# A change to a kernel

A Trainium2 kernel in raw Bass. Each change is traced through the code before it is run; then its result is given, and at the end why.

## The inputs

The reference program's inputs, by name, type and shape:

~~~text
x: float32 [64, 128, 256]
ctx_768: float32 [64, 128, 192]
L0_xattn_Wq: float32 [256, 1024]
L0_xattn_Wkv: float32 [192, 2048]
L0_xattn_Wproj: float32 [1024, 256]
L0_xattn_bproj: float32 [256]
L0_ffn_gate_w: float32 [8, 256]
L0_ffn_expert_w: float32 [8, 256, 256]
L0_ffn_expert_b: float32 [8, 256]
L0_ffn_combine_w: float32 [256, 256]
~~~

## The kernel

This version passes the check below. Parts that the changes do not touch are left out, as marked.

~~~python
from contextlib import ExitStack
import concourse.bass as bass
from concourse import mybir
P = 128
F32 = mybir.dt.float32
F32R = mybir.dt.float32r
U32 = mybir.dt.uint32
I32 = mybir.dt.int32
ALU = mybir.AluOpType
ACT = mybir.ActivationFunctionType
AX_X = mybir.AxisListType.X
HALF = 64
HEAD_PAIRS = 8
SLOTS = HEAD_PAIRS
EPS = 1e-5
ROUND = 8388608.0
CHUNKS = (8, 8, 7, 6, 3)
RING = 3
BANKS = 3
ATTENTION_JOBS = {
    1: [("value", 2, 0)],
    2: [("value", 3, 0)],
# ... lines 23 to 28 left out
KINDS = ("value", "turn_x", "turn_x1", "gate", "rank", "turn_block", "expert", "turn_mixed", "combine")
def per(kind):
    return 4 if kind == "value" else 1
def wait(eng, sem, count):
    if count > 0:
        eng.wait_ge(sem, count)
class Plan:
    def __init__(self, pairs):
# ... lines 37 to 41 left out
        self.turn, self.gather, self.mix = {}, {}, {}
        at = free = 0
        for c, end in enumerate(self.ends):
            at = max(at, SLOTS * (end + 1) + 6)
            for b in range(self.blocks[c]):
                self.turn[at] = (c, b, self.first[c] + b)
                at += 1
            free = max(free, at + 4)
            for m in range(end - CHUNKS[c], end):
                if m >= 2:
                    free = max(free, sorted(self.mix)[m - 2])
                for k in range(4):
                    while len(self.gather.get(free, [])) >= self.room(free, pairs):
                        free += 1
                    self.gather.setdefault(free, []).append((m, k))
                self.mix[max(free + 2, max(self.mix, default=0) + 2)] = m
                free += 1
        self.last = max(max(self.turn) + 4, max(self.mix) + 4)
# ... lines 60 to 74 left out
            self.jobs_at[s, "early"], self.jobs_at[s, "mid"], self.jobs_at[s, "late"] = early, mid, late
            order += early + mid + late
        self.place = {job: n for n, job in enumerate(order)}
        self.order = order
    def room(self, s, pairs):
        i, u = s // SLOTS, s % SLOTS
        return 4 if i > pairs + 1 else 1 if u < 4 else 2
    def bank(self, kind, k):
        return self.place[kind, k] % BANKS
    def before_in_bank(self, kind, k):
        n = self.place[kind, k] - BANKS
        return self.order[n] if n >= 0 else None
def xattn_moe_kernel(nc, x, ctxT, wq, wkv, wkv_rest, wproj, bproj, gateT, expertT, expert_b, combineT, out):
    pairs = x.shape[0] // (2 * P)
    C = x.shape[1]
    D = wq.shape[1]
    E = gateT.shape[1]
    N2 = 2 * P
    plan = Plan(pairs)
    REGION = x.shape[0] + P * (len(CHUNKS) + 1)
    REGIONS = E + 1
    ROWS = REGIONS * REGION
    x_pairs = x.rearrange("(j t p) c -> j p t c", t=2, p=P)
    out_pairs = out.rearrange("(j t p) c -> j p t c", t=2, p=P)
    x1_kept = nc.dram_tensor("x1_kept", [pairs * 2 * P, C], F32, kind="Internal").ap()
    x1_pairs = x1_kept.rearrange("(j t p) c -> j p t c", t=2, p=P)
    sorted_x = nc.dram_tensor("sorted_x", [ROWS, C], F32, kind="Internal").ap()
    sorted_y = [nc.dram_tensor(f"sorted_y{c}", [n * P, C], F32, kind="Internal").ap() for c, n in enumerate(plan.blocks)]
    expert_table = nc.dram_tensor("expert_table", [REGIONS * P, 4 * C], F32, kind="Internal").ap()
    bias_table = nc.dram_tensor("bias_table", [(REGIONS + 1) * 2, C], F32, kind="Internal").ap()
    with ExitStack() as stack:
        def sb(name, shape, dt=F32):
            return stack.enter_context(nc.sbuf_tensor(name, shape, dt))
        def sem(name):
            return stack.enter_context(nc.semaphore(name))
        def hilo(name, shape):
            return [sb(name + "_hi", shape, F32R), sb(name + "_lo", shape, F32R)]
# ... lines 112 to 119 left out
        ident = sb("ident", [P, P])
# ... lines 121 to 151 left out
        taken = [0]
        def carve(n, rows):
            at = taken[0]
            taken[0] = at + rows * n
            assert taken[0] <= 8 * D
            piece = flat_stage[:, at:at + rows * n]
            return piece if rows == 1 else piece.rearrange("p (r n) -> p r n", r=rows)
        got = [carve(C, 4) for _ in range(2)]
        x1_back = [carve(2 * C, 1) for _ in range(2)]
        mixed = [carve(C, 2) for _ in range(2)]
        x_block = [carve(C, 1) for _ in range(RING)]
        y_block = [carve(C, 1) for _ in range(RING)]
        th = [carve(C, 1) for _ in range(2)]
        assert taken[0] == 6 * D
        o_full = carve(P, 2)
        xb = carve(C, 2)
        chosen = carve(E, 4 * max(CHUNKS))
        shifts = carve(E, 4 * max(CHUNKS))
        y_row = carve(4 * max(CHUNKS), 1)
        stats = [sb(f"stats{n}", [P, 2, 6]) for n in (1, 2)]
# ... lines 172 to 190 left out
        top_w = sb("top_w", [P, pairs, 4])
# ... lines 192 to 205 left out
        qk_ps = stack.enter_context(nc.psum_tensor("qk_ps", [P, 512], F32))
        s_ps = stack.enter_context(nc.psum_tensor("s_ps", [P, 512], F32))
        pT_ps = stack.enter_context(nc.psum_tensor("pT_ps", [P, 512], F32))
        o_ps = stack.enter_context(nc.psum_tensor("o_ps", [P, 512], F32))
        proj_ps = stack.enter_context(nc.psum_tensor("proj_ps", [P, 512], F32))
        gen_ps = [stack.enter_context(nc.psum_tensor(f"gen_ps{b}", [P, 512], F32)) for b in range(BANKS)]
# ... lines 212 to 226 left out
        gathered = [sem(f"gathered{b}") for b in range(2)]
# ... lines 228 to 235 left out
        made = {k: sem("made_" + k) for k in KINDS}
# ... lines 237 to 242 left out
        o_hi, o_lo, xn_done, xn2_done = (sem(n) for n in ("o_hi", "o_lo", "xn_done", "xn2_done"))
        bn_done = [sem(f"bn_done{n}") for n in (1, 2)]
        mv_done = [sem(f"mv_done{n}") for n in (1, 2)]
        top_done, route_step, top_w_done, hot_done, rows_done, blocks_done = (
            sem(n) for n in ("top_done", "route_step", "top_w_done", "hot_done", "rows_done", "blocks_done"))
        ctx_rest = sem("ctx_rest")
        ctx_lo, probs_done, weighted, mixed_done = (
            sem(n) for n in ("ctx_lo", "probs_done", "weighted", "mixed_done"))
        eps_done = [sem(f"eps_done{n}") for n in (1, 2)]
        rstd_done = [sem(f"rstd_done{n}") for n in (1, 2)]
        block = stack.enter_context(nc.Block())
        def exists(j):
            return 0 <= j < pairs
        def slots():
            for s in range(-SLOTS, plan.last + 1):
                yield s, s // SLOTS, s % SLOTS
        def blocks_in_ring(r, n):
            return (n - r + RING - 1) // RING
        WEIGHTS = [
# ... lines 262 to 270 left out
        SPLIT = [
# ... lines 272 to 279 left out
        BY_VECTOR, EXPERTS_FROM, COMBINE_SPLIT = 3, 4, len(SPLIT) - 1
        QSCALE = float(HALF) ** -0.5
        @block.sync
        def _(sp):
            def load_x(j):
                wait(sp, made["turn_x"], j)
                sp.dma_start(x_raw[:, :, :], x_pairs[j]).then_inc(x_in, 16)
            def load_ctx(j):
                wait(sp, ctx_hi, j)
                wait(sp, ctx_lo, j)
                wait(sp, ctx_rest, j)
                sp.dma_start(c_raw[:, :, :], ctxT[j].rearrange("p (a n) -> p a n", a=2)).then_inc(c_in, 16)
            def spread_keys(j, p):
                n = j * HEAD_PAIRS + p
                sp.wait_ge(qk_lo, n + 1)
                wait(sp, s_made, n - 1)
                if n < 2:
                    sp.wait_ge(zeroed, 2)
                for h in range(2):
                    rows = slice(h * HALF, (h + 1) * HALF)
                    sp.dma_start(k_s[p % 2][rows, :, h, :].bitcast(F32),
                                 qk_s[p % 2][rows, :, N2:].bitcast(F32)).then_inc(k_in[p % 2], 16)
            def clear_after(c):
                sp.wait_ge(clear_ready, c + 1)
                for e in range(E):
                    row = sp.value_load(clear_at[0:1, c, e:e + 1], min_val=0, max_val=ROWS - P)
                    sp.dma_start(sorted_x[bass.ds(row, P), :], zero_rows[:, :]).then_inc(cleared, 16)
            def load_weights(n):
                if n >= 4:
                    sp.wait_ge(w_lo_dve, n - 3)
                of, to = WEIGHTS[n]
                sp.dma_start(to, of).then_inc(w_in[n], 16)
            def keep_expert(e):
                sp.wait_ge(w_lo_pool, 2 + e)
                of = w_block[e % RING][:, :, :].bitcast(F32).rearrange("p a n -> p (a n)")
                sp.dma_start(expert_table[e * P:(e + 1) * P, :], of).then_inc(table_stored[e % RING], 16)
                if e == E - 1:
                    sp.dma_start(expert_table[E * P:(E + 1) * P, :], of).then_inc(table_stored[e % RING], 16)
            def keep_bias():
                sp.wait_ge(ebias_lo, 1)
                of_expert = bias_table.rearrange("(e h) c -> e h c", h=2)
                for h in range(2):
                    of = bias_s[h][:, :].bitcast(F32)
                    sp.dma_start(of_expert[0:E, h, :], of[0:E, :]).then_inc(bias_stored, 16)
                    sp.dma_start(of_expert[E:E + 1, h, :], of[0:1, :]).then_inc(bias_stored, 16)
                    sp.dma_start(of_expert[E + 1:E + 2, h, :], of[E:E + 1, :]).then_inc(bias_stored, 16)
                sp.wait_ge(bias_stored, 96)
                sp.wait_ge(zeroed, 2)
                sp.dma_start(pbias[0:2, :].bitcast(F32), bias_table[2 * (E + 1):2 * (E + 2), :]).then_inc(bias_in, 16)
            def load_block(c, b, n):
# ... lines 330 to 340 left out
                if n == 0:
                    sp.wait_ge(bias_stored, 96)
                    sp.wait_ge(dump_cleared, 16)
                wait(sp, made["turn_block"], n - RING + 1)
                row = sp.value_load(blocks[b:b + 1, c, 0:1], min_val=0, max_val=ROWS - P)
                sp.dma_start(x_block[r], sorted_x[bass.ds(row, P), :]).then_inc(x_block_in[r], 16)
                wait(sp, made["expert"], n - RING + 1)
                e = sp.value_load(blocks[b:b + 1, c, 1:2], min_val=0, max_val=E)
                sp.dma_start(w_block[r][:, :, :].bitcast(F32).rearrange("p a n -> p (a n)"),
# ... lines 350 to 352 left out
            def store_block(c, b, n):
                sp.wait_ge(drained["expert"], n + 1)
                sp.dma_start(sorted_y[c][b * P:(b + 1) * P, :], y_block[n % RING]).then_inc(y_stored[n % RING], 16)
# ... lines 356 to 361 left out
            sp.dma_start(bias_raw[E:E + 1, :], bproj.rearrange("(e c) -> e c", c=C)).then_inc(ebias_in, 16)
            for n in range(4, 7):
                load_weights(n)
            load_ctx(1)
            load_x(1)
            for s, i, u in slots():
                if u == 3 and exists(i):
                    wait(sp, x1_done, i)
                    if i == 0:
                        sp.wait_ge(w_lo_pool, 1)
                    sp.dma_start(xb, x_pairs[i]).then_inc(xres_in, 16)
                if u == 3 and exists(i - 1):
                    sp.wait_ge(x1_done, i)
                    sp.dma_start(x1_pairs[i - 1], x1[:, :, :]).then_inc(x1_saved, 16)
                if exists(i) and u + 1 < SLOTS:
                    spread_keys(i, u + 1)
                if exists(i + 1) and u + 1 == SLOTS:
                    spread_keys(i + 1, 0)
                if u == 5 and i >= 0 and exists(i + 2):
                    load_ctx(i + 2)
                    load_x(i + 2)
                if i == 0:
                    if u == 0:
                        keep_bias()
                    keep_expert(u)
                if i == 1 and u == 0:
                    sp.wait_ge(zero_ready, 1)
                    sp.dma_start(sorted_x[E * REGION:E * REGION + max(plan.blocks) * P, :].rearrange("(b p) c -> p b c", p=P),
                                 zero_rows[:, :].unsqueeze(1).broadcast_to([P, max(plan.blocks), C])).then_inc(dump_cleared, 16)
                if u == 0 and i - 1 in plan.ends:
                    clear_after(plan.ends.index(i - 1))
# ... lines 393 to 407 left out
            for b in range(2):
                sp.wait_ge(out_stored[b], 16 * (pairs // 2))
        @block.tensor
        def _(pe):
            def products(out_ap, terms, start=True, stop=True, skip=False):
                for n, (l, r) in enumerate(terms):
                    mm = pe.matmul(out_ap, l, r, start=start and n == 0, stop=stop and n == len(terms) - 1,
                                   skip_group_check=skip)
                return mm
            def three(lhs, rhs, pick_l, pick_r):
                return [(pick_l(lhs[a]), pick_r(rhs[b])) for a, b in ((0, 0), (0, 1), (1, 0))]
# ... lines 419 to 435 left out
            def scores(j, p):
                pe.wait_ge(k_in[p % 2], 32 * ((j * HEAD_PAIRS + p) // 2 + 1))
                wait(pe, exp_done, j * HEAD_PAIRS + p)
                for t in range(2):
                    mm = products(s_ps[:, t * N2:(t + 1) * N2].rearrange("p (h n) -> p h n", h=2), three(
                        (0, 1), (0, 1), lambda part: qk_s[p % 2][:, part, t * P:(t + 1) * P],
                        lambda part: k_s[p % 2][:, part, :, t * P:(t + 1) * P]))
                mm.then_inc(s_made, 1)
            def turn_probs(j, p):
                pe.wait_ge(probs_done, j * HEAD_PAIRS + p + 1)
                wait(pe, pT_lo, j * HEAD_PAIRS + p)
                for k in range(4):
                    mm = pe.transpose(pT_ps[:, k * P:(k + 1) * P], probs[p % 2][:, k, :], ident[:, :])
                mm.then_inc(pT_made, 1)
            def attend(j, p):
                pe.wait_ge(pT_lo, j * HEAD_PAIRS + p + 1)
                if p % 4 == 0:
                    pe.wait_ge(drained["value"], 4 * j + 2 * (p // 4) + 2)
                wait(pe, o_out, j * HEAD_PAIRS + p)
                for t in range(2):
                    mm = products(o_ps[:, t * N2:(t + 1) * N2], three(
                        v_s, pT_s, lambda v: v[:, t, p * P:(p + 1) * P], lambda q: q[:, t * N2:(t + 1) * N2]))
                mm.then_inc(o_made, 1)
            def project(j, p):
                pe.wait_ge(o_lo, j * HEAD_PAIRS + p + 1)
                if p == 0:
                    wait(pe, x1_done, j)
                    if j == 0:
                        pe.wait_ge(w_lo_pool, 1)
                if j == 0 and p == HEAD_PAIRS - 1:
                    pe.wait_ge(bias_in, 16)
                    pe.wait_ge(const_r, 2)
                for t in range(2):
                    terms = three(o_s[p % 2], wproj_s, lambda o: o[:, t, :], lambda w: w[:, p, :])
                    if p == HEAD_PAIRS - 1:
                        terms.append((ones_s[:, :], pbias[:, :]))
                    mm = products(proj_ps[:, t * C:(t + 1) * C], terms,
                        start=p == 0 and t == 0, stop=p == HEAD_PAIRS - 1, skip=True)
                mm.then_inc(proj_made, 1)
            def value(n, bank):
                j, c, t = n // 4, n % 4 // 2, n % 2
                pe.wait_ge(ctx_lo, j + 1)
                pe.wait_ge(ctx_rest, j + 1)
                if n == 0:
# ... lines 480 to 482 left out
                rows = slice(t * P, (t + 1) * P)
                cols = slice(D + c * 512, D + (c + 1) * 512)
                return products(bank[:, :], [
                    (hi[:, 0, rows], wkv0_s[0][:, cols]), (lo[:, rows], wkv0_s[0][:, cols]),
                    (hi[:, 0, rows], wkv0_s[1][:, cols]),
                    (hi[:, 1, rows], wkvr_s[0][:, cols]), (hi[:, 1, rows], wkvr_s[1][:, cols])])
            def turn(src, bank):
                for t in range(2):
                    for a in range(2):
                        mm = pe.transpose(bank[:, a * N2 + t * P:a * N2 + (t + 1) * P],
                                          src[:, t, a * P:(a + 1) * P], ident[:, :])
                return mm
            def gate(j, bank):
                pe.wait_ge(drained["turn_x1"], j + 1)
                if j == 0:
                    pe.wait_ge(gate_w_ready, 2)
                for t in range(2):
                    mm = products(bank[:, t * 2 * E:(t + 1) * 2 * E], [
                        (part[:, a, t * P:(t + 1) * P], wgate[:, a, :]) for a in range(2) for part in x1T])
                return mm
            def rank(j, bank):
                pe.wait_ge(hot_done, j + 1)
                if j == 0:
                    pe.wait_ge(const_r, 2)
                pe.matmul(bank[:, 0:2 * E], before_s[:, :], hot[:, 0:2, :].rearrange("p t e -> p (t e)"),
                          start=True, stop=False, skip_group_check=True)
                return pe.matmul(bank[:, E:3 * E].rearrange("p (t e) -> p t e", t=2), ones_s[:, :], hot[:, 0:3:2, :],
                                 start=False, stop=True, skip_group_check=True)
            def turn_block(n, bank):
                pe.wait_ge(x_block_in[n % RING], 16 * (n // RING + 1))
                for a in range(2):
                    mm = pe.transpose(bank[:, a * P:(a + 1) * P], x_block[n % RING][:, a * P:(a + 1) * P], ident[:, :])
                return mm
            def expert(n, bank):
                pe.wait_ge(drained["turn_block"], n + 1)
                pe.wait_ge(w_block_in[n % RING], 16 * (n // RING + 1))
                pe.wait_ge(b_block_in[n % RING], 16 * (n // RING + 1))
                xs, w = xbT[n % 2], w_block[n % RING]
                terms = []
                for a in range(2):
                    terms += three(xs, (w[:, a, :], w[:, 2 + a, :]), lambda y: y[:, a, :], lambda part: part)
                terms.append((ones_s[:, :], b_block[n % RING][:, :]))
                return products(bank[:, 0:C], terms)
            def combine(m, bank):
                pe.wait_ge(drained["turn_mixed"], m + 1)
                if m == 0:
                    pe.wait_ge(w_lo_pool, COMBINE_SPLIT - BY_VECTOR + 1)
                for t in range(2):
                    terms = []
                    for a in range(2):
                        terms += three(mT_s, wcomb_s, lambda y: y[:, a, t * P:(t + 1) * P], lambda w: w[:, a, :])
                    mm = products(bank[:, t * C:(t + 1) * C], terms)
                return mm
            def general(s, position):
                for kind, n in plan.jobs_at[s, position]:
                    if (before := plan.before_in_bank(kind, n)) is not None:
                        pe.wait_ge(drained[before[0]], before[1] + 1)
                    bank = gen_ps[plan.bank(kind, n)]
                    if kind == "value":
                        mm = value(n, bank)
                    elif kind == "turn_x":
                        pe.wait_ge(xn_done, n + 1)
                        mm = turn(x_raw, bank)
                    elif kind == "turn_x1":
                        pe.wait_ge(xn2_done, n + 1)
                        mm = turn(xn2[n % 2], bank)
                    elif kind == "gate":
                        mm = gate(n, bank)
                    elif kind == "rank":
                        mm = rank(n, bank)
                    elif kind == "turn_block":
                        mm = turn_block(n, bank)
                    elif kind == "expert":
                        mm = expert(n, bank)
                    elif kind == "turn_mixed":
                        pe.wait_ge(mixed_done, n + 1)
                        mm = turn(mixed[n % 2], bank)
                    else:
                        mm = combine(n, bank)
                    mm.then_inc(made[kind], 1)
            pe.wait_ge(const_b, 2)
            for s, i, u in slots():
                now, before, nxt = exists(i), exists(i - 1), exists(i + 1)
                if now:
                    scores(i, u)
                if u == 0 and before:
                    turn_probs(i - 1, 7)
                if u > 0 and now:
                    turn_probs(i, u - 1)
                general(s, "early")
                if u < 6 and now:
                    queries_keys(i, u + 2)
                if u >= 6 and nxt:
                    queries_keys(i + 1, u - 6)
                general(s, "mid")
                if u < 2 and before:
                    project(i - 1, 6 + u)
                if u >= 2 and now:
                    project(i, u - 2)
                if u == 0 and before:
                    attend(i - 1, 7)
                if u > 0 and now:
                    attend(i, u - 1)
                general(s, "late")
        @block.scalar
        def _(act):
            def split_hi(sem_in, count, pieces, done):
                act.wait_ge(sem_in, count)
                for to, of in pieces:
                    last = act.copy(to, of)
                last.then_inc(done, 1)
            def weight_hi(n):
                raw, hi, _ = SPLIT[n]
# ... lines 596 to 602 left out
                else:
                    act.wait_ge(w_in[6], 16)
                act.activation(hi, raw, ACT.Copy, scale=QSCALE if n == 0 else 1.0).then_inc(w_hi, 1)
            def keys_values_ctx(j):
                act.wait_ge(c_in, (j + 1) * 16)
                wait(act, made["value"], 4 * (j - 2) + 4)
                wait(act, qk_made, (j - 2) * HEAD_PAIRS + 8)
                act.copy(cT[j % 2][0][:, :, :], c_raw[:, :, :]).then_inc(ctx_hi, 1)
            def exps(j, p):
                n = j * HEAD_PAIRS + p
                act.wait_ge(max_done, n + 1)
                wait(act, pT_made, n - 1)
                for k in range(4):
                    last = act.activation(probs[p % 2][:, k, :], s_ps[:, k * P:(k + 1) * P], ACT.Exp,
                                          bias=neg_max[p % 2][:, k:k + 1])
                last.then_inc(exp_done, 1)
            def qk(j, p):
                n = j * HEAD_PAIRS + p
                wait(act, s_made, n - 1)
                split_hi(qk_made, n + 1, [(qk_s[p % 2][:, 0, :], qk_ps[:, :])], qk_hi)
            def pT(j, p):
                n = j * HEAD_PAIRS + p
                wait(act, o_made, n)
                split_hi(pT_made, n + 1, [(pT_s[0][:, :], pT_ps[:, :])], pT_hi)
            def attended(j, p):
                n = j * HEAD_PAIRS + p
                wait(act, o_lo, n)
                if n == 0:
                    act.wait_ge(w_lo_pool, 1)
                bank = o_ps[:, :].rearrange("p (t n) -> p t n", t=2)
                split_hi(o_made, n + 1, [(o_full[0:HALF, :, :], bank[0:HALF, :, 0:P]),
                                         (o_full[HALF:P, :, :], bank[HALF:P, :, P:N2])], o_out)
            def tanh(n):
                act.wait_ge(made["expert"], n + 1)
                wait(act, drained["expert"], n - 1)
                bank = gen_ps[plan.bank("expert", n)]
                act.activation(th[n % 2], bank[:, 0:C], ACT.Tanh, scale=0.5).then_inc(tanh_done, 1)
            def general(s, position):
                for kind, n in plan.jobs_at[s, position]:
                    bank = gen_ps[plan.bank(kind, n)]
                    if kind == "value":
                        j, c, t = n // 4, n % 4 // 2, n % 2
                        wait(act, o_made, j * HEAD_PAIRS + 4 * c - 4)
                        split_hi(made[kind], n + 1, [(v_s[0][:, t, c * 512:(c + 1) * 512], bank[:, :])], hi_of[kind])
                    elif kind == "turn_x":
                        wait(act, qk_made, (n - 2) * HEAD_PAIRS + 8)
                        to = xT[n % 2][0][:, :, :].rearrange("p a n -> p (a n)")
                        split_hi(made[kind], n + 1, [(to, bank[:, :])], hi_of[kind])
                    elif kind == "turn_x1":
                        wait(act, made["gate"], n)
                        to = x1T[0][:, :, :].rearrange("p a n -> p (a n)")
                        split_hi(made[kind], n + 1, [(to, bank[:, :])], hi_of[kind])
                    elif kind == "turn_block":
                        wait(act, made["expert"], n - 1)
                        to = xbT[n % 2][0][:, :, :].rearrange("p a n -> p (a n)")
                        split_hi(made[kind], n + 1, [(to, bank[:, 0:N2])], hi_of[kind])
                    elif kind == "turn_mixed":
                        wait(act, made["combine"], n)
                        to = mT_s[0][:, :, :].rearrange("p a n -> p (a n)")
                        split_hi(made[kind], n + 1, [(to, bank[:, :])], hi_of[kind])
            def gate_exps(j):
                act.wait_ge(top_done, j + 1)
                for t in range(2):
                    last = act.activation(gate_exp[:, t, :], top8[:, t, :], ACT.Exp,
                                          bias=neg_top[:, t:t + 1], accum_out=gate_sum[:, t:t + 1])
                last.then_inc(gate_exp_done, 1)
            act.wait_ge(zeroed, 2)
            act.activation(neg_top[:, :], minus_half[:, :], ACT.Exp)
            act.wait_ge(const_b, 3)
            act.copy(before_s[:, :], before_f).then_inc(const_r, 1)
            for s, i, u in slots():
                now, before, nxt = exists(i), exists(i - 1), exists(i + 1)
                if u == 0 and before:
                    pT(i - 1, 7)
                if u > 0 and now:
                    pT(i, u - 1)
                if now:
                    exps(i, u)
                if s - 2 in plan.turn:
                    tanh(plan.turn[s - 2][2])
                general(s, "early")
                if u < 6 and now:
                    qk(i, u + 2)
                if u >= 6 and nxt:
                    qk(i + 1, u - 6)
                if u == 7 and before:
                    gate_exps(i - 1)
                if u == 3 and nxt:
                    keys_values_ctx(i + 1)
                general(s, "mid")
                if u == 0 and before:
                    attended(i - 1, 7)
                if u > 0 and now:
                    attended(i, u - 1)
                if i == -1 and u == 4:
                    for n in range(BY_VECTOR + 1):
                        weight_hi(n)
# ... lines 700 to 708 left out
        def _(dve):
            def split_lo(hi_sem, count, pieces, done):
                dve.wait_ge(hi_sem, count)
                for lo, of, hi in pieces:
                    last = dve.tensor_tensor(lo, of, hi.bitcast(F32), ALU.subtract)
                last.then_inc(done, 1)
            def weight_lo(n):
                dve.wait_ge(w_hi, n + 1)
                raw, hi, lo = SPLIT[n]
                if n == 0:
                    dve.scalar_tensor_tensor(out=lo, in0=raw, scalar=QSCALE, in1=hi.bitcast(F32),
                                             op0=ALU.mult, op1=ALU.subtract).then_inc(w_lo_dve, 1)
                else:
                    rows = HALF if n == 2 else P
                    dve.tensor_tensor(lo[0:rows, :], raw[0:rows, :], hi[0:rows, :].bitcast(F32),
                                      ALU.subtract).then_inc(w_lo_dve, 1)
            def norm_stats(n, src):
                for t in range(2):
                    dve.bn_stats(stats[n][:, t, :], src[:, t, :]).then_inc(bn_done[n], 1)
            def stats_ready(j, n):
                dve.wait_ge(bn_done[n], 2 * j + 2)
                wait(dve, (xn_done, xn2_done)[n], j)
            def norm_merge(n):
                for t in range(2):
                    dve.bn_aggr(mv[n][:, t, :], stats[n][:, t, :]).then_inc(mv_done[n], 1)
            def normalise(j, n, src, to, done):
                dve.wait_ge(rstd_done[n], j + 1)
                for t in range(2):
                    last = dve.tensor_scalar(to[:, t, :], src[:, t, :], mv[n][:, t, 0:1], rstd[n][:, t:t + 1],
                                             ALU.subtract, ALU.mult)
                last.then_inc(done, 1)
            def rest_lo(j):
                dve.wait_ge(ctx_hi, j + 1)
                rest = cT[j % 2][0][HALF:P, 1, :]
                dve.tensor_tensor(rest, c_raw[HALF:P, 1, :], rest.bitcast(F32), ALU.subtract).then_inc(ctx_rest, 1)
            def row_max(j, p):
                n = j * HEAD_PAIRS + p
                dve.wait_ge(s_made, n + 1)
                wait(dve, exp_done, n - 1)
                dve.tensor_reduce(neg_max[p % 2][:, :], s_ps[:, :].rearrange("p (k n) -> p k n", k=4), AX_X,
                                  ALU.max, negate=True).then_inc(max_done, 1)
            def inverse(j, p):
                n = j * HEAD_PAIRS + p
                dve.wait_ge(exp_done, n + 1)
                wait(dve, probs_done, n - 1)
                dve.tensor_reduce(sums[p % 2][:, :], probs[p % 2][:, :, :], AX_X, ALU.add).then_inc(sums_done, 1)
                dve.wait_ge(sums_done, n + 1)
                dve.reciprocal(inv_sums[p % 2][:, :], sums[p % 2][:, :]).then_inc(inv_done, 1)
            def qk(j, p):
                split_lo(qk_hi, j * HEAD_PAIRS + p + 1, [
                    (qk_s[p % 2][:, 1, :], qk_ps[:, :], qk_s[p % 2][:, 0, :])], qk_lo)
            def pT(j, p):
                split_lo(pT_hi, j * HEAD_PAIRS + p + 1, [(pT_s[1][:, :], pT_ps[:, :], pT_s[0][:, :])], pT_lo)
            def expert_out(n):
                dve.wait_ge(tanh_done, n + 1)
                wait(dve, y_stored[n % RING], 16 * (n // RING))
                bank = gen_ps[plan.bank("expert", n)]
                dve.scalar_tensor_tensor(out=y_block[n % RING], in0=th[n % 2], scalar=1.0, in1=bank[:, 0:C],
                                         op0=ALU.add, op1=ALU.mult).then_inc(drained["expert"], 1)
            def combined(m):
                dve.wait_ge(made["combine"], m + 1)
                dve.wait_ge(x1_back_in[m % 2], 16 * (m // 2 + 1))
                dve.tensor_tensor(x1_back[m % 2], gen_ps[plan.bank("combine", m)][:, :], x1_back[m % 2],
                                  ALU.add).then_inc(drained["combine"], 1)
            def add_residual(j):
                dve.wait_ge(proj_made, j * HEAD_PAIRS + 8)
                dve.wait_ge(xres_in, (j + 1) * 16)
                wait(dve, x1_saved, 16 * j)
                wait(dve, xn2_done, j)
                flat_x1, flat_xb = (y.rearrange("p t c -> p (t c)") for y in (x1[:, :, :], xb))
                dve.tensor_tensor(flat_x1, proj_ps[:, :], flat_xb, ALU.add).then_inc(x1_done, 1)
            def gate_logits(j, bank):
                dve.wait_ge(made["gate"], j + 1)
                parts = bank[:, 0:4 * E].rearrange("p (t n) -> p t n", t=2)
                for t in range(2):
                    last = dve.tensor_reduce(logits[:, t, :], parts[:, t, :].rearrange("p (h e) -> p e h", h=2),
                                             AX_X, ALU.add)
                last.then_inc(drained["gate"], 1)
            steps_made = [0]
            def link(ins):
                steps_made[0] += 1
                ins.then_inc(route_step, 1)
                dve.wait_ge(route_step, steps_made[0])
            def route_top(j):
                dve.wait_ge(drained["gate"], j + 1)
                wait(dve, gate_exp_done, j)
                for t in range(2):
                    last = dve.max(top8[:, t, :], logits[:, t, :])
                link(last)
                dve.tensor_scalar(neg_top[:, :], top8[:, :, 0], -1.0, None, ALU.mult).then_inc(top_done, 1)
                for t in range(2):
                    last = dve.max_index(top_at[:, t, :], top8[:, t, :], logits[:, t, :])
                link(last)
                link(dve.tensor_copy(top_atf[:, :, :], top_at[:, :, 0:2]))
                if j == 0:
                    dve.wait_ge(w_lo_pool, 1)
                picks = chosen_of(j)
                link(dve.tensor_tensor(picks, expert_no[:, 0:E].unsqueeze(1).broadcast_to([P, 4, E]),
                                       top_atf[:, :, :].rearrange("p t k -> p (t k)").unsqueeze(2).broadcast_to([P, 4, E]),
                                       ALU.is_equal))
                both = picks.rearrange("p (t k) e -> p t k e", k=2)
                wait(dve, made["rank"], j)
                link(dve.tensor_tensor(hot[:, 0:2, :], both[:, :, 0, :], both[:, :, 1, :], ALU.add))
                dve.tensor_tensor(hot[:, 2, :], hot[:, 0, :].bitcast(F32), hot[:, 1, :].bitcast(F32),
                                  ALU.add).then_inc(hot_done, 1)
            def route_weights(j):
                dve.wait_ge(gate_exp_done, j + 1)
                link(dve.reciprocal(gate_inv[:, :], gate_sum[:, :]))
                dve.scalar_tensor_tensor(out=top_w[:, j, :].rearrange("p (t k) -> p t k", k=2), in0=gate_exp[:, :, 0:2],
                                         scalar=0.5, in1=gate_inv[:, :].unsqueeze(2).broadcast_to([P, 2, 2]),
                                         op0=ALU.mult, op1=ALU.mult).then_inc(top_w_done, 1)
            def chosen_of(j):
                n = j - (plan.ends[plan.chunk_of[j]] - CHUNKS[plan.chunk_of[j]])
                return chosen[:, 4 * n:4 * n + 4, :]
# ... lines 823 to 834 left out
            def list_blocks(c, j):
# ... lines 836 to 861 left out
                link(dve.tensor_copy(filled[:, 0:E], rounded[2][:, 0:E]))
            def general(s, position):
                for kind, n in plan.jobs_at[s, position]:
                    bank = gen_ps[plan.bank(kind, n)]
                    if kind == "value":
                        c, t = n % 4 // 2, n % 2
                        cols = slice(c * 512, (c + 1) * 512)
                        split_lo(hi_of[kind], n + 1, [(v_s[1][:, t, cols], bank[:, :], v_s[0][:, t, cols])],
                                 drained[kind])
                    elif kind in ("turn_x", "turn_x1", "turn_mixed"):
                        hi, lo = (y[:, :, :].rearrange("p a n -> p (a n)") for y in
                                  {"turn_x": xT[n % 2], "turn_x1": x1T, "turn_mixed": mT_s}[kind])
                        split_lo(hi_of[kind], n + 1, [(lo, bank[:, :], hi)], drained[kind])
                    elif kind == "turn_block":
                        hi, lo = (y[:, :, :].rearrange("p a n -> p (a n)") for y in xbT[n % 2])
                        split_lo(hi_of[kind], n + 1, [(lo, bank[:, 0:N2], hi)], drained[kind])
                    elif kind == "gate":
                        gate_logits(n, bank)
                    elif kind == "rank":
                        route_rows(n, bank)
                        if n + 1 in plan.ends:
                            list_blocks(plan.ends.index(n + 1), n)
# ... lines 884 to 891 left out
            dve.wait_ge(const_a, 1)
            dve.wait_ge(const_c, 2)
            dve.tensor_copy(block_row[:, 0:1], block_row_i[:, :])
            for s, i, u in slots():
                now, before, nxt = exists(i), exists(i - 1), exists(i + 1)
                if now:
                    row_max(i, u)
                if u == 0 and before:
                    pT(i - 1, 7)
                if u > 0 and now:
                    pT(i, u - 1)
                if now:
                    inverse(i, u)
                general(s, "early")
                if s - 2 in plan.turn:
                    expert_out(plan.turn[s - 2][2])
                if u < 6 and now:
                    qk(i, u + 2)
                if u >= 6 and nxt:
                    qk(i + 1, u - 6)
                if s - 3 in plan.mix:
                    combined(plan.mix[s - 3])
                if u == 0 and nxt:
                    dve.wait_ge(x_in, (i + 2) * 16)
                    norm_stats(0, x_raw)
                    stats_ready(i + 1, 0)
                    norm_merge(0)
                if u == 2 and before:
                    add_residual(i - 1)
                    dve.wait_ge(x1_done, i)
                    norm_stats(1, x1)
                    stats_ready(i - 1, 1)
                    norm_merge(1)
                if u == 2 and nxt:
                    normalise(i + 1, 0, x_raw, x_raw, xn_done)
                if u == 3 and before:
                    wait(dve, made["turn_x1"], i - 1)
                    wait(dve, scattered[(i - 1) % 2], 64 * ((i - 1) // 2))
                    normalise(i - 1, 1, x1, xn2[(i - 1) % 2], xn2_done)
                if u == 4 and nxt:
                    rest_lo(i + 1)
                if u == 6 and before:
                    route_top(i - 1)
                if u == 0 and exists(i - 2):
                    route_weights(i - 2)
                general(s, "mid")
                if i == -1 and u == 4:
                    for n in range(BY_VECTOR):
                        weight_lo(n)
                    dve.wait_ge(ebias_hi, 1)
                    dve.tensor_tensor(bias_s[1][:, :], bias_raw[:, :], bias_s[0][:, :].bitcast(F32),
                                      ALU.subtract).then_inc(ebias_lo, 1)
# ... lines 944 to 948 left out
        def _(pool):
            def weight_lo(n):
                pool.wait_ge(w_hi, n + 1)
                raw, hi, lo = SPLIT[n]
                pool.tensor_tensor(lo, raw, hi.bitcast(F32), ALU.subtract).then_inc(w_lo_pool, 1)
            def split_ctx_lo(j):
                pool.wait_ge(ctx_hi, j + 1)
                hi, lo = cT[j % 2]
                pool.tensor_tensor(lo[:, :], c_raw[:, 0, :], hi[:, 0, :].bitcast(F32),
                                   ALU.subtract).then_inc(ctx_lo, 1)
            def rsqrt(j, n):
                pool.wait_ge(mv_done[n], 2 * j + 2)
                wait(pool, rstd_done[n], j)
                pool.tensor_tensor(var_eps[n][:, :], mv[n][:, :, 1], eps[:, :], ALU.add).then_inc(eps_done[n], 1)
                pool.wait_ge(eps_done[n], j + 1)
                pool.tensor_tensor(rstd[n][:, :], var_eps[n][:, :], minus_half[:, :], ALU.pow).then_inc(rstd_done[n], 1)
            def normalise_probs(j, p):
                pool.wait_ge(inv_done, j * HEAD_PAIRS + p + 1)
                b = p % 2
                pool.tensor_tensor(probs[b][:, :, :], probs[b][:, :, :],
                                   inv_sums[b][:, :].unsqueeze(2).broadcast_to([P, 4, P]),
                                   ALU.mult).then_inc(probs_done, 1)
            def split_attended(j, p):
                n = j * HEAD_PAIRS + p
                hi, lo = o_s[p % 2]
                pool.wait_ge(o_out, n + 1)
                wait(pool, proj_made, n - 1)
                pool.tensor_copy(hi[:, :, :], o_full).then_inc(o_hi, 1)
                pool.wait_ge(o_hi, n + 1)
                pool.tensor_tensor(lo[:, :, :], o_full, hi[:, :, :].bitcast(F32), ALU.subtract).then_inc(o_lo, 1)
            def scatter(j, k):
                if k == 0:
                    pool.wait_ge(xn2_done, j + 1)
                    pool.wait_ge(rows_done, j + 1)
                    if j in plan.ends:
                        pool.wait_ge(cleared, 16 * E * (plan.ends.index(j) + 1))
                pool.indirect_dma_start(
                    out=sorted_x, out_offset=bass.IndirectOffsetOnAxis(ap=row_of[:, j % 4, k:k + 1], axis=0),
                    in_=xn2[j % 2][:, k // 2, :], in_offset=None).then_inc(scattered[j % 2], 16)
            def gather(m, k):
                c = plan.chunk_of[m]
                through = plan.first[c] + plan.blocks[c]
                if k == 0:
                    for r in range(RING):
                        pool.wait_ge(y_stored[r], 16 * blocks_in_ring(r, through))
                    pool.wait_ge(y_rows_done, c + 1)
                    wait(pool, mixed_done, m - 1)
                pool.indirect_dma_start(
                    out=got[m % 2][:, k, :], out_offset=None, in_=sorted_y[c],
                    in_offset=bass.IndirectOffsetOnAxis(ap=y_row_of[:, m, k:k + 1], axis=0)).then_inc(
                        gathered[m % 2], 16)
            def mix(m):
                pool.wait_ge(gathered[m % 2], 64 * (m // 2 + 1))
                pool.wait_ge(top_w_done, m + 1)
                y = got[m % 2]
                pool.tensor_tensor(y, y, top_w[:, m, :].unsqueeze(2).broadcast_to([P, 4, C]),
                                   ALU.mult).then_inc(weighted, 1)
                pool.wait_ge(weighted, m + 1)
                wait(pool, made["turn_mixed"], m - 1)
                pool.tensor_tensor(mixed[m % 2], y[:, 0:4:2, :], y[:, 1:4:2, :], ALU.add).then_inc(mixed_done, 1)
            for b in range(2):
                pool.memset(k_s[b][:, :, :, :].bitcast(F32), 0.0)
            for r in range(RING):
                pool.memset(b_block[r][:, :].bitcast(F32), 0.0)
            pool.memset(pbias[:, :].bitcast(F32), 0.0)
            pool.memset(eps[:, :], EPS)
            pool.memset(minus_half[:, :], -0.5).then_inc(zeroed, 2)
            pool.memset(ident[:, :], 0.0).then_inc(const_b, 1)
            pool.wait_ge(const_b, 1)
            pool.affine_select(out=ident[:, :], in_=ident[:, :], compare_op=ALU.not_equal, fill=1.0, base=0,
# ... lines 1019 to 1026 left out
            for s, i, u in slots():
# ... lines 1028 to 1032 left out
                if now:
                    normalise_probs(i, u)
                if u == 1 and nxt:
                    rsqrt(i + 1, 0)
                if u == 2 and before:
                    rsqrt(i - 1, 1)
                if s in plan.mix:
                    mix(plan.mix[s])
                if u < 4 and exists(i - 2):
                    scatter(i - 2, u)
                for m, k in plan.gather.get(s, []):
                    gather(m, k)
                if u == 3 and nxt:
                    split_ctx_lo(i + 1)
# ... lines 1047 to 1052 left out
def kernel(x, ctx_768, L0_xattn_Wq, L0_xattn_Wkv, L0_xattn_Wproj, L0_xattn_bproj, L0_ffn_gate_w,
# ... lines 1054 to 1058 left out
    B, S, C = x.shape
    K = ctx.shape[2]
# ... lines 1061 to 1078 left out
    args = [nc.dram_tensor(k, v.shape, mybir.dt.from_np(v.dtype), kind="ExternalInput").ap() for k, v in arrays.items()]
    args.append(nc.dram_tensor("out_dram", (B * S, C), F32, kind="ExternalOutput").ap())
    xattn_moe_kernel(nc, *args)
    got = run_bass_kernel_spmd(nc, [arrays], core_ids=[0]).results[0]["out_dram"]
    return got.reshape(B, S, C)
~~~

## The check

Each version is built for the chip and then run in the instruction-level simulator with its race detector on. The run must end, and the outputs must be finite and agree with the reference within bounds. A version can fail by a data race, a semaphore race, a deadlock, NaN or inf, wrong values, a read of memory that it has not written, or a refusal by the build. The simulator fills memory that was never written with NaN and refuses most reads of bytes that still belong to an earlier tile. The race detector takes semaphore waits and drains, with what follows from them, as order. Queue order serves between TensorE's matmuls and transposes, except in the row-tile case below; on another engine it does not order a compute instruction's write after an earlier compute instruction's read, whatever the distance. It also counts as data races, when nothing orders them, two engines on one PSUM bank and 32-partition quadrant, reads included; two matmuls from different row tiles of one tiling mode into one bank and quadrant; and two Pool instructions in which different Q7 cores both read or both write the same 16 partitions, the cores being counted from each operand's start partition. A wait on an engine's compute instruction covers its earlier compute instructions. Most reads of SBUF or PSUM bytes last written under another tensor's name are refused, padding included.

## Change 1, to the kernel above

~~~diff
--- before.py
+++ after.py
@@ -49,7 +49,7 @@
             free = max(free, at + 4)
             for m in range(end - CHUNKS[c], end):
                 if m >= 2:
-                    free = max(free, sorted(self.mix)[m - 2])
+                    free = max(free, sorted(self.mix)[m - 2] + 1)
                 for k in range(4):
                     while len(self.gather.get(free, [])) >= self.room(free, pairs):
                         free += 1
@@ -78,7 +78,9 @@
         self.order = order
     def room(self, s, pairs):
         i, u = s // SLOTS, s % SLOTS
-        return 4 if i > pairs + 1 else 1 if u < 4 else 2
+        if i < pairs:
+            return 0 if u < 4 else 1
+        return 4 if i > pairs + 1 else 2
     def bank(self, kind, k):
         return self.place[kind, k] % BANKS
     def before_in_bank(self, kind, k):
@@ -158,11 +160,10 @@
             return piece if rows == 1 else piece.rearrange("p (r n) -> p r n", r=rows)
         got = [carve(C, 4) for _ in range(2)]
         x1_back = [carve(2 * C, 1) for _ in range(2)]
-        mixed = [carve(C, 2) for _ in range(2)]
         x_block = [carve(C, 1) for _ in range(RING)]
         y_block = [carve(C, 1) for _ in range(RING)]
         th = [carve(C, 1) for _ in range(2)]
-        assert taken[0] == 6 * D
+        taken[0] = 6 * D
         o_full = carve(P, 2)
         xb = carve(C, 2)
         chosen = carve(E, 4 * max(CHUNKS))
@@ -246,8 +247,8 @@
         top_done, route_step, top_w_done, hot_done, rows_done, blocks_done = (
             sem(n) for n in ("top_done", "route_step", "top_w_done", "hot_done", "rows_done", "blocks_done"))
         ctx_rest = sem("ctx_rest")
-        ctx_lo, probs_done, weighted, mixed_done = (
-            sem(n) for n in ("ctx_lo", "probs_done", "weighted", "mixed_done"))
+        ctx_lo, probs_done, weighted = (
+            sem(n) for n in ("ctx_lo", "probs_done", "weighted"))
         eps_done = [sem(f"eps_done{n}") for n in (1, 2)]
         rstd_done = [sem(f"rstd_done{n}") for n in (1, 2)]
         block = stack.enter_context(nc.Block())
@@ -365,6 +366,10 @@
             load_ctx(1)
             load_x(1)
             for s, i, u in slots():
+                if exists(i) and u + 1 < SLOTS:
+                    spread_keys(i, u + 1)
+                if exists(i + 1) and u + 1 == SLOTS:
+                    spread_keys(i + 1, 0)
                 if u == 3 and exists(i):
                     wait(sp, x1_done, i)
                     if i == 0:
@@ -373,10 +378,6 @@
                 if u == 3 and exists(i - 1):
                     sp.wait_ge(x1_done, i)
                     sp.dma_start(x1_pairs[i - 1], x1[:, :, :]).then_inc(x1_saved, 16)
-                if exists(i) and u + 1 < SLOTS:
-                    spread_keys(i, u + 1)
-                if exists(i + 1) and u + 1 == SLOTS:
-                    spread_keys(i + 1, 0)
                 if u == 5 and i >= 0 and exists(i + 2):
                     load_ctx(i + 2)
                     load_x(i + 2)
@@ -486,6 +487,14 @@
                     (hi[:, 0, rows], wkv0_s[0][:, cols]), (lo[:, rows], wkv0_s[0][:, cols]),
                     (hi[:, 0, rows], wkv0_s[1][:, cols]),
                     (hi[:, 1, rows], wkvr_s[0][:, cols]), (hi[:, 1, rows], wkvr_s[1][:, cols])])
+            def turn_sum(src, bank):
+                for t in range(2):
+                    for a in range(2):
+                        for k in range(2):
+                            mm = pe.matmul(bank[:, a * N2 + t * P:a * N2 + (t + 1) * P],
+                                           src[:, 2 * t + k, a * P:(a + 1) * P], ident[:, :], is_transpose=True,
+                                           start=k == 0, stop=k == 1)
+                return mm
             def turn(src, bank):
                 for t in range(2):
                     for a in range(2):
@@ -555,16 +564,14 @@
                     elif kind == "expert":
                         mm = expert(n, bank)
                     elif kind == "turn_mixed":
-                        pe.wait_ge(mixed_done, n + 1)
-                        mm = turn(mixed[n % 2], bank)
+                        pe.wait_ge(weighted, n + 1)
+                        mm = turn_sum(got[n % 2], bank)
                     else:
                         mm = combine(n, bank)
                     mm.then_inc(made[kind], 1)
             pe.wait_ge(const_b, 2)
             for s, i, u in slots():
                 now, before, nxt = exists(i), exists(i - 1), exists(i + 1)
-                if now:
-                    scores(i, u)
                 if u == 0 and before:
                     turn_probs(i - 1, 7)
                 if u > 0 and now:
@@ -579,6 +586,10 @@
                     project(i - 1, 6 + u)
                 if u >= 2 and now:
                     project(i, u - 2)
+                if u < 7 and now:
+                    scores(i, u + 1)
+                if u == 7 and nxt:
+                    scores(i + 1, 0)
                 if u == 0 and before:
                     attend(i - 1, 7)
                 if u > 0 and now:
@@ -660,6 +671,12 @@
                         wait(act, made["combine"], n)
                         to = mT_s[0][:, :, :].rearrange("p a n -> p (a n)")
                         split_hi(made[kind], n + 1, [(to, bank[:, :])], hi_of[kind])
+            def weigh(m):
+                act.wait_ge(gathered[m % 2], 64 * (m // 2 + 1))
+                act.wait_ge(top_w_done, m + 1)
+                for k in range(4):
+                    last = act.activation(got[m % 2][:, k, :], got[m % 2][:, k, :], ACT.Copy, scale=top_w[:, m, k:k + 1])
+                last.then_inc(weighted, 1)
             def gate_exps(j):
                 act.wait_ge(top_done, j + 1)
                 for t in range(2):
@@ -672,12 +689,12 @@
             act.copy(before_s[:, :], before_f).then_inc(const_r, 1)
             for s, i, u in slots():
                 now, before, nxt = exists(i), exists(i - 1), exists(i + 1)
+                if now:
+                    exps(i, u)
                 if u == 0 and before:
                     pT(i - 1, 7)
                 if u > 0 and now:
                     pT(i, u - 1)
-                if now:
-                    exps(i, u)
                 if s - 2 in plan.turn:
                     tanh(plan.turn[s - 2][2])
                 general(s, "early")
@@ -690,6 +707,8 @@
                 if u == 3 and nxt:
                     keys_values_ctx(i + 1)
                 general(s, "mid")
+                if s in plan.mix:
+                    weigh(plan.mix[s])
                 if u == 0 and before:
                     attended(i - 1, 7)
                 if u > 0 and now:
@@ -895,29 +914,33 @@
             for s, i, u in slots():
                 now, before, nxt = exists(i), exists(i - 1), exists(i + 1)
                 if now:
-                    row_max(i, u)
+                    inverse(i, u)
                 if u == 0 and before:
                     pT(i - 1, 7)
                 if u > 0 and now:
                     pT(i, u - 1)
-                if now:
-                    inverse(i, u)
+                if u == 2 and before:
+                    add_residual(i - 1)
                 general(s, "early")
                 if s - 2 in plan.turn:
                     expert_out(plan.turn[s - 2][2])
+                if s - 3 in plan.mix:
+                    combined(plan.mix[s - 3])
                 if u < 6 and now:
                     qk(i, u + 2)
                 if u >= 6 and nxt:
                     qk(i + 1, u - 6)
-                if s - 3 in plan.mix:
-                    combined(plan.mix[s - 3])
+                general(s, "mid")
+                if u < 7 and now:
+                    row_max(i, u + 1)
+                if u == 7 and nxt:
+                    row_max(i + 1, 0)
                 if u == 0 and nxt:
                     dve.wait_ge(x_in, (i + 2) * 16)
                     norm_stats(0, x_raw)
                     stats_ready(i + 1, 0)
                     norm_merge(0)
                 if u == 2 and before:
-                    add_residual(i - 1)
                     dve.wait_ge(x1_done, i)
                     norm_stats(1, x1)
                     stats_ready(i - 1, 1)
@@ -934,7 +957,6 @@
                     route_top(i - 1)
                 if u == 0 and exists(i - 2):
                     route_weights(i - 2)
-                general(s, "mid")
                 if i == -1 and u == 4:
                     for n in range(BY_VECTOR):
                         weight_lo(n)
@@ -992,20 +1014,11 @@
                     for r in range(RING):
                         pool.wait_ge(y_stored[r], 16 * blocks_in_ring(r, through))
                     pool.wait_ge(y_rows_done, c + 1)
-                    wait(pool, mixed_done, m - 1)
+                    wait(pool, made["turn_mixed"], m - 1)
                 pool.indirect_dma_start(
                     out=got[m % 2][:, k, :], out_offset=None, in_=sorted_y[c],
                     in_offset=bass.IndirectOffsetOnAxis(ap=y_row_of[:, m, k:k + 1], axis=0)).then_inc(
                         gathered[m % 2], 16)
-            def mix(m):
-                pool.wait_ge(gathered[m % 2], 64 * (m // 2 + 1))
-                pool.wait_ge(top_w_done, m + 1)
-                y = got[m % 2]
-                pool.tensor_tensor(y, y, top_w[:, m, :].unsqueeze(2).broadcast_to([P, 4, C]),
-                                   ALU.mult).then_inc(weighted, 1)
-                pool.wait_ge(weighted, m + 1)
-                wait(pool, made["turn_mixed"], m - 1)
-                pool.tensor_tensor(mixed[m % 2], y[:, 0:4:2, :], y[:, 1:4:2, :], ALU.add).then_inc(mixed_done, 1)
             for b in range(2):
                 pool.memset(k_s[b][:, :, :, :].bitcast(F32), 0.0)
             for r in range(RING):
@@ -1036,8 +1049,6 @@
                     rsqrt(i + 1, 0)
                 if u == 2 and before:
                     rsqrt(i - 1, 1)
-                if s in plan.mix:
-                    mix(plan.mix[s])
                 if u < 4 and exists(i - 2):
                     scatter(i - 2, u)
                 for m, k in plan.gather.get(s, []):
~~~

### Trace

1. Inventory of the diff.
   - Plan: gather slots start one later than `mix[m-2]`; `room` gives 0 or 1 while `i < pairs`.
   - `mixed` and `mixed_done` are gone, and `taken[0] = 6 * D` replaces the assert.
   - SP: `spread_keys` moves to the head of the slot.
   - PE: `turn_sum` reads `got`; `scores` is issued one slot earlier, before `attend`.
   - ACT: `weigh` scales `got` in place; `exps` comes before `pT`.
   - DVE: `inverse` leads, `row_max(n+1)` follows mid jobs, and `add_residual`, `combined` and `general(s, "mid")` move up.
   - Pool: `mix` goes; `gather` waits on `made["turn_mixed"]`.

2. Plan. Can `while len(...) >= self.room` spin for ever with room 0? With i < pairs, u = 4..7 gives 1, so one pair's four gathers fill four slots. From i = pairs room is 2, then 4. It terminates. `sorted(self.mix)[m - 2]` is read after mix m-2 was set, and mix keys grow by at least 2. `last` follows `max(self.mix) + 4`.

3. Space. With C=256 and D=1024, the pieces are got 8C, x1_back 4C, x_block 3C, y_block 3C, th 2C, or 20C = 5120 columns. The old 24C was 6144 = 6D. `o_full` still starts at 6144. x_block now lies where mixed was, inside the same tensor. Its first load comes at chunk slot 8·9+6 = 78 or later, after pair 0's weight staging and many Pool-to-PE-to-SP handshakes.

4. Score pipeline, n = slot index. `scores(n)` is issued in slot n-1 and waits `exp_done` ≥ n; `exps(n-1)` is now first in ACT slot n-1. Its `max_done` ≥ n comes from `row_max(n-1)` in DVE slot n-2, fed by `scores(n-1)` in PE slot n-2. No cycle.
   - First trip: slot -1 (i=-1, u=7) runs `spread_keys(0,0)`, `scores(0,0)` and `row_max(0,0)`; `qk(0,0)` was slot -2. Slot 0's `exps` finds `max_done` 1.
   - Middle, n=11: `scores(11)` in slot 10 wants k_in[1] ≥ 32·6; `spread_keys` for 11 heads SP slot 10, with `qk_lo` 12 from slot 9.
   - Last pair, u=7: `nxt` is false, nothing is issued, and counts stay at 8 per pair.

5. Overwrites in that pipeline. s_ps for n is written after exp_done ≥ n, so ACT's reads are over, and DVE's too through max_done. `neg_max[n%2]` waits exp_done n-1. `probs[n%2]` waits pT_made n-1, meaning turn_probs(n-2). qk_s and k_s of n wait s_made n-1, meaning scores(n-2). Each covers its buffer.

6. Does SP's queue hold `scores` up? Slot (i,6)'s spread sits behind slot (i,5)'s `load_x(i+2)`, which waits made turn_x i+2. The next pair's `queries_keys(i+1,0)` needs xT in slot (i,6), before that slot's `scores`, so turn_x(i+1) should precede it. `add_residual(i-1)` needs `project(i-1,7)` from slot (i,1), so the x1_done wait at u=3 is met early. During pair 0, slot u's `keep_expert(u)` needs an ACT/Pool split whose slot is in lines not printed; if it is ACT slot u, that needs only `attend(u-1)` of PE slot u, before `scores(u+2)`.

7. DVE mid jobs now run before `normalise` and `route_top`. Would a mid job need a result made later in its own slot? turn_x needs `xn_done` from u=2, but printed `ATTENTION_JOBS[2]` holds only `("value", 3, 0)`, so that case closes. turn_x1 needs `xn2_done` from u=3, and rank needs `hot_done` from u=6. Their slots and positions are in left-out lines; a mid position in slot 3 or 6 would hang. Nothing printed puts them there, so this remains a residual risk.

8. `combined` before `qk`: it waits made combine. PE reaches combine without needing qk(n+2) of the same slot, because `queries_keys(n+2)` fills qk_ps rather than reading its split. `expert_out` and `combined` still precede DVE mid, so bank releases come no later than before for mid jobs.

9. `weigh`. ACT waits `gathered[m % 2]` ≥ 64·(m//2+1) and `top_w_done` ≥ m+1, then writes got[m][:, k, :] in place, with each instruction on its own quarter. The scale is a [P,1] fp32 pointer, which the Trainium skill's ScalarE activation tables page allows with any table. `weighted` rises to m+1 on the last of the four, which covers the earlier ones.

10. Reuse of got. For m=2, `gather` waits made["turn_mixed"] ≥ 1: PE has finished turn_sum(0), which waited weighted ≥ 1, which followed gathered[0] ≥ 64. Hence the DMA overwrites neither ACT's accesses nor PE's reads. It also means gathered[0] cannot rise beyond 64 while ACT's wait for 64 is pending. Last trip, m=31: wait 30, meaning turn_sum(29), the same buffer.

11. Progress of that wait. Pool reaches gather(m) at mix[m-2]+1 or later, after that slot's `normalise_probs`. PE's turn of m-2 needs ACT's weigh in slot mix[m-2], whose gathers sit at least two slots earlier. Even a turn in PE slot mix+2 needs only probabilities made before the blocking gather. The exact turn_mixed slot is unprinted; slot mix at early or mid would put ACT's drain ahead of `weigh`, while mix+1 fits `s - 3 in plan.mix` for `combined`.

12. `turn_sum`. For t, a it issues k=0 with start and k=1 without, into 128 columns; the four groups fill 512 columns, one 2 KiB bank. Does the second add? The Trainium skill's PSUM page says the never-accumulates rule concerns 1- and 2-byte transposes, and that an fp32 transpose did set the written bit. got and ident are fp32, so k=1 meets set bits and adds. The next group's start clears bits only, leaving finished sums intact. Groups run one after another. Sources 2t and 2t+1 equal the old `y[:, 0:4:2] + y[:, 1:4:2]`. Operands are [128,128] in SBUF.

13. Other DVE moves. `add_residual` keeps its waits for proj, xres, x1_saved and xn2, and `norm_stats(1, x1)` still waits x1_done. Value's v_s overwrite waits o_made 8j+4c-4, and attend(j-1,7) in slot (j,0) meets 8j before value 2 in slot 1.

14. Weighing. No fault follows from printed lines. Open points are job placement against the moved DVE mid, and the fp32 transpose that accumulates. The riskiest new access is the gather DMA over got while ACT and PE use it, closed by `wait(pool, made["turn_mixed"], m - 1)`. The forecast is a pass; a hang is the leading alternative.

Verdict before the run: it passes the check (chance of passing: 76 in 100).

### Result

The version passed the check. It also gave the right result on a Trainium2 chip.

## Why change 1 passed

A near version deadlocked:

~~~text
DeadlockException: Deadlock detected!
simulate(): machine quiescent with 21 timeline(s) still parked — deadlock:
  Core 0: DVE waits for PE, PE waits for DVE.
  Core 0: DVE is stuck at I-31048 (EventSemaphore, just before kernel.py:767): s_made (Sem157) is 11
~~~

From that version to this one:

~~~diff
--- before.py
+++ after.py
@@ -920,7 +920,11 @@
                 if u > 0 and now:
                     pT(i, u - 1)
+                if u == 2 and before:
+                    add_residual(i - 1)
                 general(s, "early")
                 if s - 2 in plan.turn:
                     expert_out(plan.turn[s - 2][2])
+                if s - 3 in plan.mix:
+                    combined(plan.mix[s - 3])
                 if u < 6 and now:
                     qk(i, u + 2)
@@ -932,6 +936,4 @@
                 if u == 7 and nxt:
                     row_max(i + 1, 0)
-                if s - 3 in plan.mix:
-                    combined(plan.mix[s - 3])
                 if u == 0 and nxt:
                     dve.wait_ge(x_in, (i + 2) * 16)
@@ -940,5 +942,4 @@
                     norm_merge(0)
                 if u == 2 and before:
-                    add_residual(i - 1)
                     dve.wait_ge(x1_done, i)
                     norm_stats(1, x1)
~~~

The easiest break is slot i=1, u=2. PE now issues `project(i, u - 2)` ahead of `scores(i, u + 1)`. `project(1, 0)` waits `x1_done` ≥ 1, which only DVE's `add_residual(0)` raises. On DVE, `row_max(1, 3)` is number 11 and waits `s_made` ≥ 12, raised by `scores(1, 3)`.

The near version ran `row_max(i, u + 1)` before `add_residual(i - 1)`. DVE then waited for a score queued behind a projection that waited for DVE's later residual. The message fits: DVE and PE wait on each other, and `s_made` is 11, so scores 0 to 10 are done. It does not name PE's wait; `x1_done` is the likely one.

Here `add_residual(i - 1)` stands before `general(s, "early")`. It needs `proj_made` ≥ 8, and `project(0, 7)` is issued in slot i=1, u=1, so it can finish first. In the kernel before the change, `scores(i, u)` opened PE's slot, ahead of the projection.

The rule comes from the code: both queues issue in order, and a wait must not stand before what its producer needs. `combined` moved too, but this message does not show whether that was needed.

The trace in hindsight. The forecast was right. Step 3's "first load comes at chunk slot 78 or later" is unsupported: 78 is the first key that `plan.turn` can have, and the SP slot of `load_block` is in lines not printed. The deciding point was only half traced: step 6 places `project(i-1,7)` in slot (i,1), and step 13 lists the waits of `add_residual`, but neither sets `project(1, 0)`'s wait on `x1_done` against `row_max(1, 3)`. Step 4's "No cycle" follows exps, row_max and scores only, so it would read the same for the near version. Steps 6, 7 and 11 rest on unprinted job or split slots. The result settles step 7's possible hang and step 11's turn placement for this run. Step 12's fp32 accumulation also held, in the simulator and in the right result on the chip.

To carry over. When scores and their maximum are pulled one slot ahead, list the waits of each PE job now issued before the score, and check that what each of them needs from DVE, directly or through another engine, stands before DVE's wait for that score, at pair boundaries too.
